# GpSimd weight-splitting path: how the rounded high part of the shared expert's weights is produced inside the attention loop, with the split helper reorganised

A Trainium2 kernel in raw Bass, reviewed for correctness before it was run.

## The reference

~~~python
import numpy as np
import jax
import jax.numpy as jnp
def _softmax(x, axis=-1):
    return jax.nn.softmax(x, axis=axis)
def _gelu(x):
    return jax.nn.gelu(x, approximate=True)
def _silu(x):
    return jax.nn.silu(x)
def _sigmoid(x):
    return jax.nn.sigmoid(x)
def _layernorm(x, axis=-1, eps=1e-05):
    m = jnp.mean(x, axis=axis, keepdims=True)
    v = jnp.var(x, axis=axis, keepdims=True)
    return (x - m) / jnp.sqrt(v + eps)
def _scatter_add(tgt, idx, src, axis=0):
    return tgt.at[idx].add(src)
def _segment_sum(src, seg, n):
    return jax.ops.segment_sum(src, seg, n)
kernel_name = 'mk_early_fusion_d1_tok_img1024_r4_e8c935'
def setup_inputs(seed: int=0):
    np.random.seed(seed)
    _w = jnp.asarray
    def _rec_inputs():
        import jax
        import jax.numpy as jnp
        _rk = jax.random.key(seed)
        x = -0.00016672 + 0.999947 * jax.random.normal(jax.random.fold_in(_rk, 1), (32, 3, 64, 64), jnp.float32)
        txt = 0.435037 + 1.14557 * jax.random.normal(jax.random.fold_in(_rk, 2), (32, 32, 256), jnp.float32)
        return (x, txt)
    x, txt = _rec_inputs()
    def _L0_tok_setup():
        import jax, jax.numpy as jnp
        import numpy as np
        PATCH = 16
        EPS = 1e-05
        def _patchify(img, p):
            B, C, H, W = img.shape
            h, w = (H // p, W // p)
            x = img.reshape(B, C, h, p, w, p)
            x = x.transpose(0, 2, 4, 1, 3, 5)
            return x.reshape(B, h, w, C * p * p)
        def _layernorm(x, gamma):
            mu = x.mean(axis=-1, keepdims=True)
            var = ((x - mu) ** 2).mean(axis=-1, keepdims=True)
            return (x - mu) * jax.lax.rsqrt(var + EPS) * gamma
        def _posemb_sincos_2d(h, w, dim, temperature=10000.0, dtype=jnp.float32):
            y, x = jnp.meshgrid(jnp.arange(h, dtype=dtype), jnp.arange(w, dtype=dtype), indexing='ij')
            omega = jnp.arange(dim // 4, dtype=dtype) / (dim // 4 - 1)
            omega = 1.0 / temperature ** omega
            y = y.reshape(-1)[:, None] * omega[None, :]
            x = x.reshape(-1)[:, None] * omega[None, :]
            return jnp.concatenate([jnp.sin(x), jnp.cos(x), jnp.sin(y), jnp.cos(y)], axis=1)
        key = jax.random.key(seed)
        k1, k2, k3, k4 = jax.random.split(key, 4)
        patch_dim = 3 * PATCH * PATCH
        dim = 256
        img = jax.random.normal(k1, (64, 3, 96, 96), dtype=jnp.float32)
        ln1_w = jax.random.uniform(k2, (patch_dim,), dtype=jnp.float32, minval=0.9, maxval=1.1)
        W = jax.random.normal(k3, (dim, patch_dim), dtype=jnp.float32) * 0.02
        ln2_w = jax.random.uniform(k4, (dim,), dtype=jnp.float32, minval=0.9, maxval=1.1)
        return {'img': img, 'ln1_w': ln1_w, 'W': W, 'ln2_w': ln2_w}
    _L0_tok_all = _L0_tok_setup()
    _L0_tok_in = {k: v for k, v in _L0_tok_all.items() if k in ('ln1_w', 'W', 'ln2_w')}
    del _L0_tok_all
    def _L0_attn_setup():
        import jax, jax.numpy as jnp
        import numpy as np
        import math
        N_HEAD = 16
        K_SPARSE = 64
        key = jax.random.key(seed)
        ks = jax.random.split(key, 12)
        B, T, C = (1, 512, 256)
        s = 0.02
        return {'x': jax.random.normal(ks[0], (B, T, C), jnp.float32), 'Wq': jax.random.normal(ks[1], (C, C), jnp.float32) * s, 'bq': jax.random.normal(ks[2], (C,), jnp.float32) * s, 'Wk': jax.random.normal(ks[3], (C, C), jnp.float32) * s, 'bk': jax.random.normal(ks[4], (C,), jnp.float32) * s, 'Wv': jax.random.normal(ks[5], (C, C), jnp.float32) * s, 'bv': jax.random.normal(ks[6], (C,), jnp.float32) * s, 'Wo': jax.random.normal(ks[7], (C, C), jnp.float32) * s, 'bo': jax.random.normal(ks[8], (C,), jnp.float32) * s, 'Wks': jax.random.normal(ks[9], (C,), jnp.float32) * s, 'bks': jax.random.normal(ks[10], (), jnp.float32) * s}
    _L0_attn_all = _L0_attn_setup()
    _L0_attn_in = {k: v for k, v in _L0_attn_all.items() if k in ('Wq', 'bq', 'Wk', 'bk', 'Wv', 'bv', 'Wo', 'bo', 'Wks', 'bks')}
    del _L0_attn_all
    def _L0_ffn_setup():
        import jax, jax.numpy as jnp
        import numpy as np
        D_MODEL = 256
        D_FF = 1024
        N_EXP = 8
        TOP_K = 2
        def _gelu(x):
            return jax.nn.gelu(x, approximate=False)
        key = jax.random.key(seed)
        ks = jax.random.split(key, 12)
        s = 0.02
        return {'x': jax.random.normal(ks[0], (4, 512, D_MODEL), dtype=jnp.float32), 'shared_w1': jax.random.normal(ks[1], (D_MODEL, D_FF), dtype=jnp.float32) * s, 'shared_b1': jnp.zeros((D_FF,), jnp.float32), 'shared_w2': jax.random.normal(ks[2], (D_FF, D_MODEL), dtype=jnp.float32) * s, 'shared_b2': jnp.zeros((D_MODEL,), jnp.float32), 'router_w': jax.random.normal(ks[3], (D_MODEL, N_EXP), dtype=jnp.float32) * s, 'router_b': jnp.zeros((N_EXP,), jnp.float32), 'exp_w1': jax.random.normal(ks[4], (N_EXP, D_MODEL, D_FF), dtype=jnp.float32) * s, 'exp_b1': jnp.zeros((N_EXP, D_FF), jnp.float32), 'exp_w2': jax.random.normal(ks[5], (N_EXP, D_FF, D_MODEL), dtype=jnp.float32) * s, 'exp_b2': jnp.zeros((N_EXP, D_MODEL), jnp.float32)}
    _L0_ffn_all = _L0_ffn_setup()
    _L0_ffn_in = {k: v for k, v in _L0_ffn_all.items() if k in ('shared_w1', 'shared_b1', 'shared_w2', 'shared_b2', 'router_w', 'router_b', 'exp_w1', 'exp_b1', 'exp_w2', 'exp_b2')}
    del _L0_ffn_all
    return {'x': x, 'txt': txt, 'L0_tok_ln1_w': _L0_tok_in['ln1_w'], 'L0_tok_W': _L0_tok_in['W'], 'L0_tok_ln2_w': _L0_tok_in['ln2_w'], 'L0_attn_Wq': _L0_attn_in['Wq'], 'L0_attn_bq': _L0_attn_in['bq'], 'L0_attn_Wk': _L0_attn_in['Wk'], 'L0_attn_bk': _L0_attn_in['bk'], 'L0_attn_Wv': _L0_attn_in['Wv'], 'L0_attn_bv': _L0_attn_in['bv'], 'L0_attn_Wo': _L0_attn_in['Wo'], 'L0_attn_bo': _L0_attn_in['bo'], 'L0_attn_Wks': _L0_attn_in['Wks'], 'L0_attn_bks': _L0_attn_in['bks'], 'L0_ffn_shared_w1': _L0_ffn_in['shared_w1'], 'L0_ffn_shared_b1': _L0_ffn_in['shared_b1'], 'L0_ffn_shared_w2': _L0_ffn_in['shared_w2'], 'L0_ffn_shared_b2': _L0_ffn_in['shared_b2'], 'L0_ffn_router_w': _L0_ffn_in['router_w'], 'L0_ffn_router_b': _L0_ffn_in['router_b'], 'L0_ffn_exp_w1': _L0_ffn_in['exp_w1'], 'L0_ffn_exp_b1': _L0_ffn_in['exp_b1'], 'L0_ffn_exp_w2': _L0_ffn_in['exp_w2'], 'L0_ffn_exp_b2': _L0_ffn_in['exp_b2']}
def reference(x, txt, L0_tok_ln1_w, L0_tok_W, L0_tok_ln2_w, L0_attn_Wq, L0_attn_bq, L0_attn_Wk, L0_attn_bk, L0_attn_Wv, L0_attn_bv, L0_attn_Wo, L0_attn_bo, L0_attn_Wks, L0_attn_bks, L0_ffn_shared_w1, L0_ffn_shared_b1, L0_ffn_shared_w2, L0_ffn_shared_b2, L0_ffn_router_w, L0_ffn_router_b, L0_ffn_exp_w1, L0_ffn_exp_b1, L0_ffn_exp_w2, L0_ffn_exp_b2):
    import jax
    import jax.numpy as jnp
    def _L0_tok_ref(img, ln1_w, W, ln2_w):
        import jax, jax.numpy as jnp
        import numpy as np
        PATCH = 16
        EPS = 1e-05
        def _patchify(img, p):
            B, C, H, W = img.shape
            h, w = (H // p, W // p)
            x = img.reshape(B, C, h, p, w, p)
            x = x.transpose(0, 2, 4, 1, 3, 5)
            return x.reshape(B, h, w, C * p * p)
        def _layernorm(x, gamma):
            mu = x.mean(axis=-1, keepdims=True)
            var = ((x - mu) ** 2).mean(axis=-1, keepdims=True)
            return (x - mu) * jax.lax.rsqrt(var + EPS) * gamma
        def _posemb_sincos_2d(h, w, dim, temperature=10000.0, dtype=jnp.float32):
            y, x = jnp.meshgrid(jnp.arange(h, dtype=dtype), jnp.arange(w, dtype=dtype), indexing='ij')
            omega = jnp.arange(dim // 4, dtype=dtype) / (dim // 4 - 1)
            omega = 1.0 / temperature ** omega
            y = y.reshape(-1)[:, None] * omega[None, :]
            x = x.reshape(-1)[:, None] * omega[None, :]
            return jnp.concatenate([jnp.sin(x), jnp.cos(x), jnp.sin(y), jnp.cos(y)], axis=1)
        patches = _patchify(img, PATCH)
        B, h, w, d = patches.shape
        x = patches.reshape(B, h * w, d)
        x = _layernorm(x, ln1_w)
        x = jnp.einsum('bnd,ed->bne', x, W)
        x = _layernorm(x, ln2_w)
        pe = _posemb_sincos_2d(h, w, x.shape[-1], dtype=x.dtype)
        return x + pe[None, :, :]
    def _L0_attn_ref(x, Wq, bq, Wk, bk, Wv, bv, Wo, bo, Wks, bks):
        import jax, jax.numpy as jnp
        import numpy as np
        import math
        N_HEAD = 16
        K_SPARSE = 64
        B, T, C = x.shape
        nh = N_HEAD
        hs = C // nh
        k_val = min(K_SPARSE, T)
        q = (x @ Wq.T + bq).reshape(B, T, nh, hs).transpose(0, 2, 1, 3)
        k = (x @ Wk.T + bk).reshape(B, T, nh, hs).transpose(0, 2, 1, 3)
        v = (x @ Wv.T + bv).reshape(B, T, nh, hs).transpose(0, 2, 1, 3)
        key_scores = x @ Wks + bks
        pos = jnp.arange(T)
        causal = pos[None, :] <= pos[:, None]
        masked = jnp.where(causal[None], key_scores[:, None, :], -jnp.inf)
        _, top_k_idx = jax.lax.top_k(masked, k_val)
        top_k_idx = jnp.minimum(top_k_idx, pos[None, :, None])
        bi = jnp.arange(B)[:, None, None, None]
        hi = jnp.arange(nh)[None, :, None, None]
        gi = top_k_idx[:, None, :, :]
        sparse_k = k[bi, hi, gi]
        sparse_v = v[bi, hi, gi]
        scale = 1.0 / math.sqrt(hs)
        logits = jnp.einsum('bhtd,bhtkd->bhtk', q, sparse_k) * scale
        probs = jax.nn.softmax(logits, axis=-1)
        out = jnp.einsum('bhtk,bhtkd->bhtd', probs, sparse_v)
        out = out.transpose(0, 2, 1, 3).reshape(B, T, C)
        return out @ Wo.T + bo
    def _L0_ffn_ref(x, shared_w1, shared_b1, shared_w2, shared_b2, router_w, router_b, exp_w1, exp_b1, exp_w2, exp_b2):
        import jax, jax.numpy as jnp
        import numpy as np
        D_MODEL = 256
        D_FF = 1024
        N_EXP = 8
        TOP_K = 2
        def _gelu(x):
            return jax.nn.gelu(x, approximate=False)
        leading = x.shape[:-1]
        d = x.shape[-1]
        xf = x.reshape(-1, d)
        T = xf.shape[0]
        h_shared = _gelu(xf @ shared_w1 + shared_b1) @ shared_w2 + shared_b2
        logits = xf @ router_w + router_b
        routing = jax.nn.softmax(logits, axis=-1)
        sel_w, sel_idx = jax.lax.top_k(routing, TOP_K)
        sel_w = sel_w / (jnp.sum(sel_w, axis=-1, keepdims=True) + 1e-09)
        combine = jnp.zeros((T, N_EXP), routing.dtype)
        combine = combine.at[jnp.arange(T)[:, None], sel_idx].add(sel_w)
        residual = jnp.zeros_like(xf)
        for e in range(N_EXP):
            h = _gelu(xf @ exp_w1[e] + exp_b1[e])
            y = h @ exp_w2[e] + exp_b2[e]
            residual = residual + combine[:, e:e + 1] * y
        out = h_shared + residual
        return out.reshape(*leading, d)
    h = _L0_tok_ref(x, L0_tok_ln1_w, L0_tok_W, L0_tok_ln2_w)
    h = jnp.concatenate([h, txt], axis=1)
    h = h + _L0_attn_ref(_layernorm(h, axis=-1), L0_attn_Wq, L0_attn_bq, L0_attn_Wk, L0_attn_bk, L0_attn_Wv, L0_attn_bv, L0_attn_Wo, L0_attn_bo, L0_attn_Wks, L0_attn_bks)
    h = h + _L0_ffn_ref(_layernorm(h, axis=-1), L0_ffn_shared_w1, L0_ffn_shared_b1, L0_ffn_shared_w2, L0_ffn_shared_b2, L0_ffn_router_w, L0_ffn_router_b, L0_ffn_exp_w1, L0_ffn_exp_b1, L0_ffn_exp_w2, L0_ffn_exp_b2)
    return h
_drawn_inputs = setup_inputs
def setup_inputs(seed=0):
    import zlib
    import numpy as np
    out = dict(_drawn_inputs(seed))
    spreads = {'L0_ffn_shared_b1': (0.0, 0.309),
     'L0_ffn_shared_b2': (0.0, 0.1),
     'L0_ffn_router_b': (0.0, 0.1),
     'L0_ffn_exp_b1': (0.0, 0.395),
     'L0_ffn_exp_b2': (0.0, 0.1)}
    factors = {'L0_attn_Wq': 8.0,
     'L0_attn_bq': 35.917,
     'L0_attn_Wk': 8.0,
     'L0_attn_bk': 64.0,
     'L0_attn_bv': 8.0,
     'L0_attn_bo': 3.175,
     'L0_attn_Wks': 64.0}
    for name, (base, spread) in spreads.items():
        noise = np.random.default_rng([zlib.crc32(name.encode()), seed]).standard_normal(out[name].shape)
        drawn = base * np.exp(spread * noise) if base else spread * noise
        out[name] = jnp.asarray(drawn.astype(out[name].dtype))
    for name, factor in factors.items():
        out[name] = (out[name] * factor).astype(out[name].dtype)
    return out
~~~

## The kernel before

This version passed the check below.

Parts that the change does not touch are left out, as marked.

~~~python
from contextlib import ExitStack
import numpy as np
import concourse.bass as bass
from concourse import mybir
F32 = mybir.dt.float32
BF16 = mybir.dt.bfloat16
F32R = mybir.dt.float32r
I32 = mybir.dt.int32
U32 = mybir.dt.uint32
ALU = mybir.AluOpType
ACT = mybir.ActivationFunctionType
AX = mybir.AxisListType
P = 128
IMAGES, CHANNELS, SIDE, PATCH = 32, 3, 64, 16
GRID = SIDE // PATCH
IMG_TOK = GRID * GRID
TXT_TOK = 32
SEQ = IMG_TOK + TXT_TOK
D = 256
KD = D // P
PD = CHANNELS * PATCH * PATCH
KP = PD // P
HEADS, HS = 16, 16
FF = 1024
KF = FF // P
EXPERTS, TOP = 8, 2
EPS = 1e-5
TOKENS = IMAGES * SEQ
TILES = TOKENS // P
ROUNDS = 4
R_IMG = IMAGES // ROUNDS
R_TOK = R_IMG * SEQ
R_TILES = R_TOK // P
UNITS = 8
SLOT_TILES = TOP * TOKENS // P + EXPERTS - 1
ALL_TILES = TILES + SLOT_TILES
FIRST = TILES // 2
SORTED = FIRST + SLOT_TILES
ORDERS = EXPERTS + 2
RING = 2
W1_AT, W2_AT = 0, KD * FF
SPLIT = W2_AT + KF * D
PIECE = 1024
KPAD = 64
def stand_alone(carrier):
    dst, src, copy = carrier
    copy(dst, src)
PRIMED = 1
def prime(engine, *sems):
    for s in sems:
        engine.sem_inc(s, PRIMED)
class Chain:
    def __init__(self, engine, sem):
        self.engine, self.sem, self.n, self.base = engine, sem, 0, 0
    def ends(self, ins):
        ins.then_inc(self.sem, 1)
        self.n += 1
        return self
    def settled(self):
        self.engine.wait_ge(self.sem, self.base + self.n)
# ... lines 61 to 68 left out
def program(nc, a, out, stop=None, dbg=None):
    ctx = ExitStack()
    with ctx:
        def sb(name, shape, dt=F32):
            return ctx.enter_context(nc.sbuf_tensor(name, shape, dt))
        def sem(name):
            return ctx.enter_context(nc.semaphore(name))
        def dram(name, shape):
            return nc.dram_tensor(name, shape, F32, kind="Internal").ap()
# ... lines 78 to 80 left out
        ps = ctx.enter_context(nc.psum_tensor("ps", [P, 8, 512], F32))
# ... lines 82 to 95 left out
        xf = sb("xf", [P, TILES, D])
        ring = sb("ring", [P, RING, 2 * SPLIT], F32R)
        b1s = sb("b1s", [P, RING, FF])
        b2s = sb("b2s", [P, RING, D])
        xn = sb("xn", [P, R_TILES, D])
        xn_t = sb("xn_t", [P, KD, R_TOK + KPAD - SEQ])
# ... lines 102 to 133 left out
        n_til = sb("n_til", [P, EXPERTS])
        one8 = sb("one8", [P, EXPERTS])
        end = sb("end", [P, EXPERTS])
        base = sb("base", [P, EXPERTS])
# ... lines 138 to 149 left out
        with ExitStack() as early:
            def sb_early(name, shape):
                return early.enter_context(nc.sbuf_tensor(name, shape, F32))
# ... lines 153 to 155 left out
            tw_t = sb_early("tw_t", [P, KP, D])
        raw = sb("raw", [P, SPLIT])
        hp = sb("hp", [P, FF])
        hg = sb("hg", [P, FF])
# ... lines 160 to 167 left out
        S = {n: sem(n) for n in (
            "c_loaded", "px_loaded", "w_loaded", "txt_loaded", "raw1_loaded", "raw2_loaded",
            "b1_0", "b1_1", "b2_0", "b2_1", "w_hi", "w_lo", "pad_set",
            "zeroed", "zero_set", "ones_set", "vec", "pool",
            "w_put", "pn_ready", "pn_tr", "pn_put", "tok_mm", "tok_taken", "tok_done",
# ... lines 173 to 180 left out
        COMBINED = [j for b in range(FIRST) for j in (b, FIRST + b)]
        block = ctx.enter_context(nc.Block())
        C_LOADS = 10
        def weights_of(o):
            if o in (0, ORDERS - 1):
                return a["shared_w1"], a["shared_w2"], a["shared_b1"], a["shared_b2"]
            return tuple(a[n][o - 1] for n in ("exp_w1", "exp_w2", "exp_b1", "exp_b2"))
        def tile_rows(dst, j):
            i, n = divmod(j, R_TILES)
            if n == 0:
                return dst[R_IMG * i:R_IMG * (i + 1), 0:IMG_TOK, :]
            b = R_IMG * i + 4 * (n - 1)
            return dst[b:b + 4, IMG_TOK:SEQ, :]
        @block.sync
        def _(sp):
            for i in range(ROUNDS):
                sp.dma_start(px[:, i], a["patches"][P * i:P * (i + 1), :]).then_inc(S["px_loaded"], 16)
            sp.dma_start(sm_tri, a["c_tri"]).then_inc(S["w_loaded"], 16)
            sp.dma_start(tw_t[:], a["tok_w"].rearrange("(k p) d -> p k d", p=P)).then_inc(S["w_loaded"], 16)
            for n, name in enumerate(("wq", "wk", "wv", "wo")):
                sp.dma_start(w_t[:, n], a[name].rearrange("(k p) d -> p k d", p=P)).then_inc(S["w_loaded"], 16)
            for i in range(ROUNDS):
                sp.dma_start(h[:, R_TILES * i + 1:R_TILES * i + 3, :],
                             a["txt"].rearrange("b s d -> (b s) d")[2 * P * i:2 * P * (i + 1)]
                             .rearrange("(n p) d -> p n d", p=P)).then_inc(S["txt_loaded"], 16)
            if stop == "tok":
                return
            own_v = own.rearrange("(t p) d -> p t d", p=P)
            for i in range(ROUNDS):
                sp.wait_ge(S["xf_kept"], PRIMED + R_TILES * (i + 1))
                sp.dma_start(own_v[:, R_TILES * i:R_TILES * (i + 1), :], xf[:, R_TILES * i:R_TILES * (i + 1), :])\
                    .then_inc(S["xf_stored"], 16)
            if stop == "attn":
                sp.wait_ge(S["xf_stored"], 16 * ROUNDS)
                return
            sp.wait_ge(S["xf_stored"], 16 * ROUNDS)
            ys_v = ys.rearrange("(t p) d -> t p d", p=P)
            rows_t = rows.rearrange("(t p) d -> t p d", p=P)
            own_t = own.rearrange("(t p) d -> t p d", p=P)
            def load(t, table, row, first=False):
                if not first:
                    sp.wait_ge(S["x_tr"], t)
                sp.dma_start(xs[:], table[bass.ds(row, 1)].rearrange("o p d -> (o p) d")).then_inc(S["xs_loaded"], 16)
            def store(n):
                sp.wait_ge(S["y_ready"], FIRST + n + 1)
                sp.dma_start(ys_v[bass.ds(n, 1)].rearrange("o p d -> (o p) d"), y[:]).then_inc(S["y_stored"], 16)
            load(0, own_t, 0, first=True)
            with sp.Fori(1, FIRST) as t:
                load(t, own_t, t)
            sp.wait_ge(S["scattered"], 16 * TOP * TILES)
            for n in range(4):
                load(FIRST + n, rows_t, n)
            with sp.Fori(4, SLOT_TILES) as n:
                load(FIRST + n, rows_t, n)
                store(n - 4)
            for n in range(4):
                load(SORTED + n, own_t, FIRST + n)
                store(SLOT_TILES - 4 + n)
            for n in range(4, FIRST):
                load(SORTED + n, own_t, FIRST + n)
            for n, j in enumerate(COMBINED):
                sp.wait_ge(S["combined"], n + 1)
                sp.dma_start(tile_rows(out, j), h[:, j, :]).then_inc(S["out_stored"], 16)
            sp.wait_ge(S["out_stored"], 16 * TILES)
        @block.gpsimd
        def _(pool):
            g = nc.gpsimd
            prime(pool, S["probs"], S["xf_kept"])
            g.memset(xf_s[:, 0, :], 0.0).then_inc(S["zero_set"], 1)
            g.memset(half[:], -0.5).then_inc(S["pool"], 1)
            g.memset(one8[:], 1.0).then_inc(S["ones_set"], 1)
            g.memset(pr[:], 0.0).then_inc(S["pool"], 1)
            g.memset(xn_t[:, :, R_TOK:], 0.0).then_inc(S["ones_set"], 1)
            g.memset(order_f[:], 0.0).then_inc(S["ones_set"], 1)
            g.memset(at_f[:], 0.0).then_inc(S["ones_set"], 1)
            W_DST = ((raw[:, W1_AT:W2_AT].rearrange("p (k f) -> p k f", k=KD), S["raw1_loaded"]),
                     (raw[:, W2_AT:SPLIT].rearrange("p (k d) -> p k d", k=KF), S["raw2_loaded"]))
            def load_raw(o, layer):
                dst, loaded = W_DST[layer]
                g.dma_start(dst, weights_of(o)[layer].rearrange("(k p) c -> p k c", p=P)).then_inc(loaded, 16)
            def load_bias(o, layer):
                dst, loaded = ((b1s, b1_loaded), (b2s, b2_loaded))[layer]
                g.dma_start(dst[:, o % RING, :], weights_of(o)[2 + layer].partition_broadcast(P))\
                    .then_inc(loaded[o % RING], 16)
            def split(piece, dst, n):
                hi = dst(0)
                g.tensor_scalar(hi, piece, 1.0, 0.0, ALU.mult, ALU.add).then_inc(S["w_hi"], 1)
                pool.wait_ge(S["w_hi"], n + 1)
                g.tensor_tensor(dst(SPLIT), piece, hi.bitcast(F32), ALU.subtract).then_inc(S["w_lo"], 1)
            PIECES = SPLIT // PIECE
            def split_layer(o, layer):
                pool.wait_ge(W_DST[layer][1], 16 * (o + 1))
                for c in range(PIECES // 2 * layer, PIECES // 2 * (layer + 1)):
                    split(raw[:, PIECE * c:PIECE * (c + 1)],
                          lambda low: ring[:, o % RING, PIECE * c + low:PIECE * (c + 1) + low], PIECES * o + c)
                pool.wait_ge(S["w_lo"], PIECES * o + PIECES // 2 * (layer + 1))
            def tell_weights(o, layer):
                pool.wait_ge((b1_loaded, b2_loaded)[layer][o % RING], 16 * (o // RING + 1))
                pool.sem_inc((S["w1_ready"], S["w2_ready"])[layer], 1)
            for o in range(RING):
                for layer in range(2):
                    load_bias(o, layer)
            def inverse_root(n, k):
                pool.wait_ge(S["ve_ready"], k)
                g.tensor_tensor(rstd[:, 0:n], ve[:, 0:n], half[:, 0:n], ALU.pow).then_inc(S["rstd_ready"], 1)
            pool.wait_ge(S["pool"], 2)
            inverse_root(4, 1)
            inverse_root(4, 2)
            if stop == "tok":
                return
            pool.wait_ge(S["tok_done"], 1)
            for layer in range(2):
                load_raw(0, layer)
            with pool.Fori(0, ROUNDS) as i:
                inverse_root(R_TILES, 2 * i + 3)
                pool.wait_ge(S["xn_ready"], R_TILES * (i + 1))
                for n in range(R_TILES):
                    h_n = h[:, bass.ds(R_TILES * i + n, 1), :].rearrange("p o d -> p (o d)")
                    g.tensor_tensor(h_n, h_n, bo[:], ALU.add).then_inc(S["hb_ready"], 1)
                for u in range(UNITS):
                    pool.wait_ge(S["recip"], UNITS * i + u + 1)
                    if u >= 2:
                        pool.wait_ge(S["pr_tr"], PRIMED + UNITS * i + u - 1)
                    else:
                        pool.wait_ge(S["pr_tr"], PRIMED + UNITS * i)
                    b = u % 2
                    g.tensor_tensor(pr[:, b, :, 0:SEQ], lg[:, b],
                                    rs[:, b].unsqueeze(2).broadcast_to([2 * SEQ, 8, SEQ]), ALU.mult)\
                        .then_inc(S["probs"], 1)
                inverse_root(R_TILES, 2 * i + 4)
                for layer in range(2):
                    pool.wait_ge(W_DST[layer][1], 16)
                split(raw[:, bass.ds(PIECE * i, PIECE)], lambda low: ring[:, 0, bass.ds(PIECE * i + low, PIECE)], i)
                for n in range(R_TILES):
                    pool.wait_ge(S["xf_ready"], PRIMED + R_TILES * i + n + 1)
                    g.tensor_copy(xf[:, bass.ds(R_TILES * i + n, 1), :].rearrange("p o d -> p (o d)"), xf_s[:, n, :])\
                        .then_inc(S["xf_kept"], 1)
            pool.wait_ge(S["w_lo"], PIECES)
            for layer in range(2):
                tell_weights(0, layer)
                load_raw(1, layer)
            pool.wait_ge(S["zeroed"], 16)
            pool.wait_ge(S["slots_ready"], 1)
            pool.wait_ge(S["xf_kept"], PRIMED + TILES)
            for j in range(TILES):
                for c in range(TOP):
                    g.indirect_dma_start(rows, bass.IndirectOffsetOnAxis(slot_i[:, c, j:j + 1], 0),
                                         xf[:, j, :], None).then_inc(S["scattered"], 16)
            for o in range(1, ORDERS):
                for layer in range(2):
                    if o >= RING:
                        gone = (S["hp_ready"], S["y_ready"])[layer]
                        if o == RING:
                            pool.wait_ge(gone, (2 - layer) * FIRST)
                        else:
                            e_ = o - RING - 1
                            done = pool.value_load(free_i[0:1, 1 - layer, e_:e_ + 1], min_val=FIRST,
                                                   max_val=2 * ALL_TILES)
                            pool.wait_ge(gone, done)
                            g.tensor_tensor(pad[0:1, o:o + 1], half[0:1, 0:1], half[0:1, 1:2], ALU.add)\
                                .then_inc(S["pad_set"], 1)
                        load_bias(o, layer)
                    split_layer(o, layer)
                    tell_weights(o, layer)
                    if o + 1 < ORDERS:
                        load_raw(o + 1, layer)
            pool.wait_ge(S["y_stored"], 16 * SLOT_TILES)
            for n, j in enumerate(COMBINED):
                if n >= 2:
                    pool.wait_ge(S["combined"], n - 1)
                for c in range(TOP):
                    g.indirect_dma_start(yr[:, n % 2, c, :], None, ys,
                                         bass.IndirectOffsetOnAxis(slot_i[:, c, j:j + 1], 0))\
                        .then_inc(yr_loaded[n % 2], 16)
        @block.scalar
        def _(act):
            s = nc.scalar
            prime(act, S["pt_put"], S["xf_put"])
            for dst, src in ((ident, a["c_ident"]), (vcols, a["vcols"]), (small, a["c_small"]),
                             (parity, a["c_parity"]), (pos, a["c_pos"]), (attn_bias, a["c_bias"]),
                             (ln2_w, a["ln2_w"].partition_broadcast(P)), (bo, a["bo"].partition_broadcast(P)),
                             (rb, a["rb"].partition_broadcast(P)), (rw, a["rw"].rearrange("(k p) e -> p k e", p=P))):
                act.dma_start(dst[:], src).then_inc(S["c_loaded"], 16)
            act.wait_ge(S["zero_set"], 1)
            act.dma_start(rows.rearrange("(t p) d -> p t d", p=P)[:],
                          xf_s[:, 0, :].unsqueeze(1).broadcast_to([P, SLOT_TILES, D])).then_inc(S["zeroed"], 16)
            if stop == "tok":
                return
            act.wait_ge(S["ones_set"], 3)
            with act.Fori(0, ROUNDS) as i:
                def xn_tile(n):
                    act.wait_ge(S["xn_tr"], R_TILES * i + n + 1)
                    src = ps[:, 4 + n, 0:KD * P].rearrange("p (k c) -> p k c", k=KD)
                    for k in range(KD):
                        dst = xn_t[:, k, 0:R_TOK].rearrange("p (b t) -> p b t", t=SEQ)
                        if n == 0:
                            o = s.copy(dst[:, :, 0:IMG_TOK], src[:, k].rearrange("p (b t) -> p b t", t=IMG_TOK))
                        else:
                            o = s.copy(dst[:, 4 * (n - 1):4 * n, IMG_TOK:],
                                       src[:, k].rearrange("p (b t) -> p b t", t=TXT_TOK))
                        o.then_inc(S["xn_put"], 1)
                for n in range(R_TILES):
                    xn_tile(n)
                for k in range(KD):
                    act.wait_ge(S["proj"], 4 * i + 2 + k + 1)
                    s.activation(k_t[:, k, :], ps[:, 2 + k, 0:R_TOK], ACT.Identity, bias=vcols[:, 8 + k:9 + k])\
                        .then_inc(S["proj_put"], 1)
                for n in range(2):
                    act.wait_ge(S["v_mm"], 2 * i + n + 1)
                    s.copy(v[:, 4 * n:4 * n + 4, :].rearrange("p b c -> p (b c)"), ps[:, 6 + n, :])\
                        .then_inc(S["v_put"], 1)
                def exps(u):
                    act.wait_ge(S["shifted"], UNITS * i + u + 1)
# ... lines 394 to 412 left out
            if stop == "attn":
                return
            def x_evac(t):
                act.wait_ge(S["x_tr"], t + 1)
# ... lines 417 to 446 left out
        def _(dve):
# ... lines 448 to 458 left out
            ch.settled()
            e.tensor_scalar(ve[:], mv[:, :, 1], EPS, None, ALU.add).then_inc(S["ve_ready"], 1)
            dve.wait_ge(S["w_loaded"], 16 * 6)
            ch.ends(e.tensor_copy(tri[:], sm_tri))
            dve.wait_ge(S["c_loaded"], 16 * C_LOADS)
            for k in range(KP):
                e.tensor_scalar(tw_t[:, k, :], tw_t[:, k, :], vcols[:, k:k + 1], None, ALU.mult)\
                    .then_inc(S["w_put"], 1)
            dve.wait_ge(S["rstd_ready"], 1)
            for i in range(ROUNDS):
                e.tensor_scalar(pn[:, i, :], px[:, i, :], mv[:, i, 0:1], rstd[:, i:i + 1], ALU.subtract, ALU.mult)\
                    .then_inc(S["pn_ready"], 1)
            for k in range(KP):
# ... lines 472 to 480 left out
            ch.settled()
            e.tensor_scalar(ve[:], mv[:, :, 1], EPS, None, ALU.add).then_inc(S["ve_ready"], 1)
            dve.wait_ge(S["rstd_ready"], 2)
            for i in range(ROUNDS):
                ch.ends(e.tensor_scalar(h[:, R_TILES * i, :], ps[:, 1 + i, 0:D], mv[:, i, 0:1], rstd[:, i:i + 1],
                                        ALU.subtract, ALU.mult))
            ch.settled()
            for i in range(ROUNDS):
                ch.ends(e.tensor_tensor(h[:, R_TILES * i, :], h[:, R_TILES * i, :], ln2_w[:], ALU.mult))
            ch.settled()
            for i in range(ROUNDS):
                ch.ends(e.tensor_tensor(h[:, R_TILES * i, :], h[:, R_TILES * i, :], pos[:], ALU.add))
            ch.settled()
            e.memset(ones[:], 1.0).then_inc(S["tok_done"], 1)
            if stop == "tok":
                return
            dve.wait_ge(S["txt_loaded"], 16 * ROUNDS)
            dve.wait_ge(S["zeroed"], 16)
            first = ch.n
            def tile_of(buf, t):
                return buf[:, bass.ds(t, 1), :].rearrange("p o d -> p (o d)")
            def norm(i, k, dst, signal):
                ch.settled_alone(spare)
                for n in range(R_TILES):
# ... lines 505 to 508 left out
                ch.settled()
                e.tensor_scalar(ve[:, 0:R_TILES], mv[:, 0:R_TILES, 1], EPS, None, ALU.add).then_inc(S["ve_ready"], 1)
                dve.wait_ge(S["rstd_ready"], k)
                for n in range(R_TILES):
                    e.tensor_scalar(dst(n), tile_of(h, R_TILES * i + n), mv[:, n, 0:1], rstd[:, n:n + 1],
                                    ALU.subtract, ALU.mult).then_inc(S[signal], 1)
            per = 2 * 2 * R_TILES + 2 * UNITS + KD * 2 + R_TILES + 16
            with dve.Fori(0, ROUNDS) as i:
                ch.loop(i, first, per)
                norm(i, 2 * i + 3, lambda n: xn[:, n, :], "xn_ready")
                for k in range(KD):
                    dve.wait_ge(S["proj"], 4 * i + k + 1)
                    for par in range(2):
                        e.tensor_scalar(qx[:, k, :, par, :],
                                        ps[:, k, 0:R_TOK].rearrange("p (b q) -> p b q", q=SEQ), vcols[:, 6 + k:7 + k],
                                        parity[:, 2 + par:3 + par], ALU.add, ALU.mult).then_inc(S["proj_put"], 1)
                def shift(u):
                    b = u % 2
# ... lines 527 to 531 left out
                    e.tensor_tensor(lg[:, b], ps[0:2 * SEQ, u % 4, 0:8 * SEQ].rearrange("p (n k) -> p n k", k=SEQ),
                                    attn_bias[:].unsqueeze(1).broadcast_to([2 * SEQ, 8, SEQ]), ALU.add)\
                        .then_inc(S["logits"], 1)
                    dve.wait_ge(S["logits"], UNITS * i + u + 1)
                    ch.ends(e.reduce_max(mx[:, b], lg[:, b], AX.X))
                    ch.settled()
                    e.tensor_tensor(lg[:, b], lg[:, b], mx[:, b].unsqueeze(2).broadcast_to([2 * SEQ, 8, SEQ]),
                                    ALU.subtract).then_inc(S["shifted"], 1)
                def denominators(u):
# ... lines 541 to 545 left out
                def select(g):
                    dve.wait_ge(S["av"], PRIMED + UNITS * i + 4 * g + 4)
                    for k in range(KD):
# ... lines 549 to 551 left out
                        ch.ends(e.tensor_scalar(odd, o2[:, :, 1, :],
                                                parity[:, 1:2], vcols[:, 10 + k:11 + k], ALU.mult, ALU.add))
                        ch.settled()
                        for dst, at_q, n_q in (
                                (o_t[:, k, 0, 4 * IMG_TOK * g:4 * IMG_TOK * (g + 1)], 0, IMG_TOK),
                                (o_t[:, k, 1 + g, :], IMG_TOK, TXT_TOK)):
                            e.scalar_tensor_tensor(
                                dst.rearrange("p (b q) -> p b q", b=4), o2[:, :, 0, at_q:at_q + n_q], parity[:, 0:1],
                                odd[:, :, at_q:at_q + n_q], ALU.mult, ALU.add).then_inc(S["o_put"], 1)
                shift(0)
                for u in range(1, UNITS):
# ... lines 563 to 569 left out
                for n in range(R_TILES):
                    dve.wait_ge(S["wo_mm"], R_TILES * i + n + 1)
                    ch.ends(e.tensor_tensor(tile_of(h, R_TILES * i + n), ps[:, n, 0:D],
                                            tile_of(h, R_TILES * i + n), ALU.add))
                dve.wait_ge(S["xf_kept"], PRIMED + R_TILES * i)
                norm(i, 2 * i + 4, lambda n: xf_s[:, n, :], "xf_ready")
                def step(ins):
                    ch.ends(ins)
# ... lines 578 to 580 left out
                step(e.tensor_tensor(g_lg[:], ps[:, 3, 0:R_TILES * EXPERTS].rearrange("p (n e) -> p n e", e=EXPERTS),
                                     rb[:].unsqueeze(1).broadcast_to(R8), ALU.add))
                step(e.reduce_max(g_red[:], g_lg[:], AX.X))
                e.tensor_tensor(g_lg[:], g_lg[:], g_red[:].unsqueeze(2).broadcast_to(R8), ALU.subtract)\
                    .then_inc(S["rt_lg"], 1)
                dve.wait_ge(S["rt_exp"], i + 1)
                step(e.reduce_sum(g_red[:], g_exp[:], AX.X))
                step(e.reciprocal(g_rec[:], g_red[:]))
                step(e.tensor_tensor(g_prob[:], g_exp[:], g_rec[:].unsqueeze(2).broadcast_to(R8), ALU.mult))
                stand_alone(spare)
                for n in range(R_TILES):
                    ch.ends(e.max(g_max[:, n], g_prob[:, n]))
                ch.settled_alone(spare)
                for n in range(R_TILES):
                    ch.ends(e.max_index(g_idx[:, n], g_max[:, n], g_prob[:, n]))
                step(e.tensor_tensor(g_red[:], g_max[:, :, 0], g_max[:, :, 1], ALU.add))
                step(e.tensor_scalar(g_red[:], g_red[:], 1e-9, None, ALU.add))
                ch.ends(e.tensor_copy(g_idf[:], g_idx[:, :, 0:TOP]))
                step(e.reciprocal(g_rec[:], g_red[:]))
                ch.ends(e.tensor_tensor(gate[:, bass.ds(R_TILES * i, R_TILES), :], g_max[:, :, 0:TOP],
                                        g_rec[:].unsqueeze(2).broadcast_to([P, R_TILES, TOP]), ALU.mult))
                for c in range(TOP):
                    e.tensor_tensor(pick[:, c, bass.ds(R_TILES * i, R_TILES), :],
                                    small[:, 43:43 + EXPERTS].unsqueeze(1).broadcast_to(R8),
                                    g_idf[:, :, c:c + 1].broadcast_to(R8), ALU.is_equal).then_inc(S["cnt_ready"], 1)
                ch.settled()
                dve.wait_ge(S["cnt_ready"], TOP * (i + 1))
            ch.leave(first, per, ROUNDS)
            if stop == "attn":
                return
            dve.wait_ge(S["cnt_ready"], TOP * ROUNDS)
            e.tensor_tensor(cnt[:], pick[:, 0], pick[:, 1], ALU.add).then_inc(S["cnt_ready"], 1)
            dve.wait_ge(S["rank_mm"], 1)
            ch.ends(e.tensor_copy(n_e[:], ps[:, 7, 0:EXPERTS]))
            ch.settled()
            ch.ends(e.tensor_tensor(n_cmp[:], n_e[:].unsqueeze(2).broadcast_to([P, EXPERTS, TILES]),
                                    small[:, 0:TILES].unsqueeze(1).broadcast_to([P, EXPERTS, TILES]), ALU.is_gt))
            ch.settled()
            ch.ends(e.reduce_sum(n_til[:], n_cmp[:], AX.X))
            ch.settled()
            ch.ends(e.tensor_scalar(n_til[:], n_til[:], 1.0, None, ALU.max))
            ch.settled()
            ch.ends(e.tensor_tensor_scan(end[:], one8[:], n_til[:], 0.0, ALU.mult, ALU.add))
            ch.settled()
            ch.ends(e.tensor_tensor(base[:], end[:], n_til[:], ALU.subtract))
            ch.settled()
            ch.ends(e.tensor_scalar(base[:], base[:], float(P), None, ALU.mult))
            ch.settled()
            ch.ends(e.tensor_tensor(where[:], ps[:, 6, 0:TILES * EXPERTS].rearrange("p (t e) -> p t e", e=EXPERTS),
                                    base[:].unsqueeze(1).broadcast_to([P, TILES, EXPERTS]), ALU.add))
            ch.settled()
            for c in range(TOP):
                ch.ends(e.tensor_tensor(wsel[:], where[:], pick[:, c], ALU.mult))
                ch.settled()
                ch.ends(e.reduce_sum(slot_f[:, c], wsel[:], AX.X))
                ch.settled()
            e.tensor_copy(slot_i[:], slot_f[:]).then_inc(S["slots_ready"], 1)
            ch.ends(e.tensor_tensor(
                t_cmp[:], small[0:1, 12:12 + SLOT_TILES].unsqueeze(2).broadcast_to([1, SLOT_TILES, EXPERTS - 1]),
                end[0:1, 0:EXPERTS - 1].unsqueeze(1).broadcast_to([1, SLOT_TILES, EXPERTS - 1]), ALU.is_ge))
            ch.settled()
            dve.wait_ge(S["ones_set"], 4)
            ch.ends(e.reduce_sum(order_f[:, FIRST:SORTED], t_cmp[:], AX.X))
            ch.ends(e.tensor_tensor(t_alt[:], t_cmp[:], small[0:1, 51:50 + EXPERTS].unsqueeze(1)
                                    .broadcast_to([1, SLOT_TILES, EXPERTS - 1]), ALU.mult))
            ch.settled()
            ch.ends(e.reduce_sum(at_f[:, FIRST:SORTED], t_alt[:], AX.X))
            ch.settled()
            ch.ends(e.tensor_scalar(at_f[:, FIRST:SORTED], at_f[:, FIRST:SORTED], -1.0, 1.0, ALU.mult, ALU.add))
            ch.ends(e.tensor_scalar(order_f[:, FIRST:SORTED], order_f[:, FIRST:SORTED], 1.0, None, ALU.add))
            ch.ends(e.tensor_scalar(order_f[:, SORTED:], order_f[:, SORTED:], float(ORDERS - 1), None, ALU.add))
            ch.ends(e.tensor_scalar(at_f[:, SORTED:], at_f[:, SORTED:], float((ORDERS - 1) % RING), None, ALU.add))
            ch.ends(e.tensor_scalar(free_f[:], end[0:1, :], float(FIRST), None, ALU.add))
            ch.settled()
            ch.ends(e.tensor_scalar(need[:], order_f[:], 1.0, None, ALU.add))
            ch.ends(e.tensor_copy(at[:], at_f[:]))
            ch.ends(e.tensor_scalar(free_i[:, 1, :], free_f[:], 2.0, None, ALU.mult))
            ch.settled()
            e.tensor_copy(free_i[:, 0, :], free_f[:]).then_inc(S["slots_ready"], 1)
            dve.wait_ge(S["slots_ready"], 2)
            def slot_of(t):
                return dve.value_load(at[0:1, bass.ds(t, 1)], min_val=0, max_val=RING - 1)
            def x_evac(t):
                dve.wait_ge(S["x_high"], t + 1)
# ... lines 665 to 667 left out
            def bias1(t, started=True):
                s_ = slot_of(t)
                for n in range(2):
# ... lines 671 to 673 left out
                    e.tensor_tensor(hp[:, 512 * n:512 * (n + 1)], ps[:, n, :],
                                    b1s[:, bass.ds(s_, 1), 512 * n:512 * (n + 1)]
                                    .rearrange("p o f -> p (o f)"), ALU.add).then_inc(S["hp_ready"], 1)
            def h_evac(t):
                for n in range(2):
# ... lines 679 to 682 left out
            def bias2(t):
                s_ = slot_of(t)
                dve.wait_ge(S["l2"], t + 1)
                e.tensor_tensor(y[:], ps[:, 4, 0:D], b2s[:, bass.ds(s_, 1), :]
                                .rearrange("p o f -> p (o f)"), ALU.add).then_inc(S["y_ready"], 1)
            def shared_out(t, h_j):
                ch.settled()
                bias2(t)
                dve.wait_ge(S["y_ready"], t + 1)
                ch.ends(e.tensor_tensor(h_j, h_j, y[:], ALU.add))
            def sorted_out(t):
                dve.wait_ge(S["y_stored"], 16 * (t - FIRST))
                bias2(t)
            def combine(n):
# ... lines 697 to 699 left out
                ch.ends(e.scalar_tensor_tensor(h[:, j, :], yr[:, n % 2, 0, :], gate[:, j, 0:1], h[:, j, :],
                                               ALU.mult, ALU.add))
                ch.settled()
                e.scalar_tensor_tensor(h[:, j, :], yr[:, n % 2, 1, :], gate[:, j, 1:2], h[:, j, :],
                                       ALU.mult, ALU.add).then_inc(S["combined"], 1)
            x_evac(0)
            bias1(0, started=False)
# ... lines 707 to 743 left out
        def _(pe):
# ... lines 745 to 761 left out
            if stop == "tok":
                return
            pe.wait_ge(S["tok_done"], 1)
            with pe.Fori(0, ROUNDS) as i:
# ... lines 766 to 857 left out
            if stop == "attn":
                return
            pe.wait_ge(S["cnt_ready"], TOP * ROUNDS + 1)
            pe.wait_ge(S["ones_set"], 3)
            last = t_.matmul(ps[:, 6, 0:TILES * EXPERTS], tri[:], cnt[:].rearrange("p t e -> p (t e)"),
                             start=True, stop=False)
            for j in range(TILES - 1):
                last = t_.matmul(ps[:, 6, EXPERTS * (j + 1):EXPERTS * TILES].rearrange("p (t e) -> p t e", e=EXPERTS),
                                 ones[:], cnt[:, j:j + 1, :].broadcast_to([P, TILES - 1 - j, EXPERTS]),
                                 start=False, stop=j == TILES - 2)
            for j in range(TILES):
# ... lines 869 to 878 left out
            def slot_of(t):
                return pe.value_load(at[0:1, bass.ds(t, 1)], min_val=0, max_val=RING - 1)
            def in_parts(dst, hi, lo, w, chunks):
                parts = ((lo, 0), (hi, SPLIT), (hi, 0))
                for c, (x_part, low) in enumerate(parts):
                    for k in range(chunks):
                        ins = t_.matmul(dst, x_part[:, k, :], w(k, low), start=(c, k) == (0, 0),
                                        stop=(c, k) == (2, chunks - 1))
                return ins
            def weights(s_, w_at, n):
                return ring[:, bass.ds(s_, 1), w_at:w_at + n].rearrange("p o f -> p (o f)")
            def need_of(t):
                return pe.value_load(need[0:1, bass.ds(t, 1)], min_val=1, max_val=ORDERS)
            def layer1(t):
                n_w = need_of(t)
# ... lines 894 to 897 left out
                for n in range(2):
                    in_parts(ps[:, n, :], x_hi, x_lo,
                             lambda k, low: weights(s_, W1_AT + FF * k + 512 * n + low, 512), KD)\
                        .then_inc(S["l1"], 1)
            def h_transpose(t):
# ... lines 903 to 909 left out
            def layer2(t):
# ... lines 911 to 914 left out
                pe.wait_ge(S["y_ready"], t)
                in_parts(ps[:, 4, 0:D], h_hi, h_lo, lambda k, low: weights(s_, W2_AT + D * k + low, D), KF)\
                    .then_inc(S["l2"], 1)
            x_transpose(0, first=True)
# ... lines 919 to 935 left out
_NAMES = {"txt": "txt", "ln2_w": "L0_tok_ln2_w", "bo": "L0_attn_bo",
# ... lines 937 to 939 left out
def constants():
# ... lines 941 to 956 left out
    return {"c_ident": np.eye(P, dtype=f), "c_bias": np.tile(bias, (2, 1)), "c_parity": parity, "c_small": small,
            "c_pos": np.tile(pe, (P // IMG_TOK, 1)),
            "c_tri": (np.arange(P)[:, None] < np.arange(P)[None, :]).astype(f)}
def laid_out(inputs):
    x = np.asarray(inputs["x"]).reshape(IMAGES, CHANNELS, GRID, PATCH, GRID, PATCH)
    turned = {"tok_w": "L0_tok_W", "wq": "L0_attn_Wq", "wk": "L0_attn_Wk", "wv": "L0_attn_Wv", "wo": "L0_attn_Wo"}
    vectors = ("L0_tok_ln1_w", "L0_attn_bq", "L0_attn_bk", "L0_attn_bv")
    return {"patches": np.ascontiguousarray(x.transpose(0, 2, 4, 1, 3, 5)).reshape(IMAGES * IMG_TOK, PD),
            "vcols": np.ascontiguousarray(
                np.concatenate([np.asarray(inputs[n]).reshape(-1, P) for n in vectors], 0).T),
            **{k: np.ascontiguousarray(np.asarray(inputs[n]).T) for k, n in turned.items()}}
def build(nc, inputs, **kw):
    arrays, aps = {}, {}
    given = {k: np.ascontiguousarray(inputs[v]) for k, v in _NAMES.items()}
    for name, arr in {**given, **laid_out(inputs), **constants()}.items():
        arrays[f"in_{name}"] = arr
        aps[name] = nc.dram_tensor(f"in_{name}", arr.shape, mybir.dt.from_np(arr.dtype), kind="ExternalInput").ap()
    out = nc.dram_tensor("out_0", (IMAGES, SEQ, D), F32, kind="ExternalOutput").ap()
    program(nc, aps, out, **kw)
    return arrays
def kernel(**inputs):
    import concourse.bacc as bacc
# ... lines 979 to 981 left out
    r = run_bass_kernel_spmd(nc, [arrays], core_ids=[0])
    return r.results[0]["out_0"]
~~~

## The change

The GpSimd engine splits each fp32 expert weight into a float32r high part and a float32r remainder, so that three matmul passes recover close to fp32 accuracy. The change keeps the remainder step in a helper, `low_part`, and lets each caller write the high part itself. Inside the attention loop over `ROUNDS`, the high part now comes from an elementwise multiply of the raw piece by a broadcast column of ones. For the later weight sets, `split_layer` keeps the multiply-and-add form.

~~~diff
--- before.py
+++ after.py
@@ -261,19 +261,21 @@
             def load_bias(o, layer):
                 dst, loaded = ((b1s, b1_loaded), (b2s, b2_loaded))[layer]
                 g.dma_start(dst[:, o % RING, :], weights_of(o)[2 + layer].partition_broadcast(P))\
                     .then_inc(loaded[o % RING], 16)
-            def split(piece, dst, n):
+            def low_part(piece, dst, n):
                 hi = dst(0)
-                g.tensor_scalar(hi, piece, 1.0, 0.0, ALU.mult, ALU.add).then_inc(S["w_hi"], 1)
                 pool.wait_ge(S["w_hi"], n + 1)
                 g.tensor_tensor(dst(SPLIT), piece, hi.bitcast(F32), ALU.subtract).then_inc(S["w_lo"], 1)
             PIECES = SPLIT // PIECE
             def split_layer(o, layer):
                 pool.wait_ge(W_DST[layer][1], 16 * (o + 1))
                 for c in range(PIECES // 2 * layer, PIECES // 2 * (layer + 1)):
-                    split(raw[:, PIECE * c:PIECE * (c + 1)],
-                          lambda low: ring[:, o % RING, PIECE * c + low:PIECE * (c + 1) + low], PIECES * o + c)
+                    def dst(low):
+                        return ring[:, o % RING, PIECE * c + low:PIECE * (c + 1) + low]
+                    piece = raw[:, PIECE * c:PIECE * (c + 1)]
+                    g.tensor_scalar(dst(0), piece, 1.0, 0.0, ALU.mult, ALU.add).then_inc(S["w_hi"], 1)
+                    low_part(piece, dst, PIECES * o + c)
                 pool.wait_ge(S["w_lo"], PIECES * o + PIECES // 2 * (layer + 1))
             def tell_weights(o, layer):
                 pool.wait_ge((b1_loaded, b2_loaded)[layer][o % RING], 16 * (o // RING + 1))
                 pool.sem_inc((S["w1_ready"], S["w2_ready"])[layer], 1)
@@ -309,9 +311,13 @@
                         .then_inc(S["probs"], 1)
                 inverse_root(R_TILES, 2 * i + 4)
                 for layer in range(2):
                     pool.wait_ge(W_DST[layer][1], 16)
-                split(raw[:, bass.ds(PIECE * i, PIECE)], lambda low: ring[:, 0, bass.ds(PIECE * i + low, PIECE)], i)
+                piece = raw[:, bass.ds(PIECE * i, PIECE)]
+                g.tensor_tensor(ring[:, 0, bass.ds(PIECE * i, PIECE)], piece,
+                                one8[:, 0:1].broadcast_to([P, PIECE]), ALU.mult)\
+                    .then_inc(S["w_hi"], 1)
+                low_part(piece, lambda low: ring[:, 0, bass.ds(PIECE * i + low, PIECE)], i)
                 for n in range(R_TILES):
                     pool.wait_ge(S["xf_ready"], PRIMED + R_TILES * i + n + 1)
                     g.tensor_copy(xf[:, bass.ds(R_TILES * i + n, 1), :].rearrange("p o d -> p (o d)"), xf_s[:, n, :])\
                         .then_inc(S["xf_kept"], 1)
~~~

## The check

The check is the build for the chip, then a run in the instruction-level simulator with its race detector on. The run must end, and the outputs must be finite and agree with the reference within bounds. The ways it can end:

A. it passes
B. a data race: two accesses to the same memory (SBUF, PSUM or DRAM) that nothing orders, a PSUM bank conflict among them
C. a semaphore race: a wait that different increments can meet, or an increment or clear that is not ordered with a wait and can change what the wait sees
D. deadlock or hang: instructions wait on each other for ever, whether the build finds the cycle, the simulator stops, or the run times out
E. NaN or inf turns up in an output or on the way
F. wrong values: finite, but they differ from the reference by more than the check allows
G. a read of memory that was never written or still holds another tile's data, or an access out of bounds
H. the build refuses the kernel: no space, an operand or instruction that the hardware rules do not allow, or a check of the builder such as low-precision accumulation
I. the chip stops the program with an error

## The review, before the run

**New read of `one8` (highest risk).** The loop now reads `one8[:, 0:1]` on GpSimd. Its only visible writer is `g.memset(one8[:], 1.0).then_inc(S["ones_set"], 1)`, and GpSimd never waits on `ones_set`. Program order alone is a weak argument on this engine, so an ordering must be found elsewhere. Two exist.

- The memsets are issued as `xf_s`, `half`, `one8`, `pr`. `pool.wait_ge(S["pool"], 2)` needs the increment of the `pr` memset, which comes after the `one8` memset on the same in-order engine.
- ScalarE runs `act.wait_ge(S["ones_set"], 3)` before its loop, and `one8` is the first of those increments. ScalarE's exponentials feed the denominators, and GpSimd waits on `S["recip"]` for all eight units of a trip before it reaches the split.

Each core also writes and reads the same 16 partitions of `one8`. The tensor is allocated in the outer context before the `early` stack, so `raw`, `hp` and `hg` cannot take its bytes. The later scan on VectorE only reads it.

**`w_hi` and `w_lo` counts.** `SPLIT` is 2·1024 + 8·256 = 4096, so `PIECES` is 4, which equals `ROUNDS`.
- In the loop, each trip adds one to `w_hi`, and `low_part(..., i)` waits for `i + 1`: 1, 2, 3, 4.
- For `o = 1`, `split_layer` passes `n = 4 + c`, so the waits are 5 to 8. The pattern continues by 4 per order.
- `w_lo` still gains one per piece, and `pool.wait_ge(S["w_lo"], PIECES)` after the loop still needs 4.
- Both semaphores are raised only by GpSimd. Moving the high-part instruction out of the helper neither drops nor doubles an increment.

**High part before remainder.** The subtraction reads `hi.bitcast(F32)` after `pool.wait_ge(S["w_hi"], n + 1)`. The new multiply carries that increment, so the read after write is still closed by a wait.

**`raw` and `ring`.** The loads are waited for by `pool.wait_ge(W_DST[layer][1], 16)` before the multiply, as before. `load_raw(1, layer)` overwrites `raw` only after `w_lo` reaches 4. Each of those increments follows the subtraction that read the piece, and that subtraction follows the multiply. TensorE sees slot 0 only after `tell_weights(0, layer)`, which follows the same wait.

**Indices.** `bass.ds(PIECE * i, PIECE)` in `ring[:, 0, ...]` covers 0 to 4095 over four trips, the same bytes that `dst(0)` names. `dst(SPLIT)` covers 4096 to 8191 of a row of 8192. In `split_layer` the nested `dst` is called within its own iteration, so late binding of `c` does no harm. The old `split` name has no remaining caller in the GpSimd block.

**Operand rules.** All operands are in SBUF with fp32 inputs and a float32r output. The remainder step is already a GpSimd `tensor_tensor` with that dtype combination and register-held offsets. A zero-step broadcast input on a GpSimd `tensor_tensor` is also already in use, for `rs` in the probabilities multiply. The Trainium skill's VectorE page states the different-quadrant hang for VectorE instructions; this one runs on GpSimd, and both inputs start at partition 0.

**Numerics.** Multiplying by 1.0 gives the same value as multiplying by 1.0 and adding 0.0, apart from the sign of zero. Rounding then depends on the float32r output, which the remainder already uses on this opcode. If this opcode rounded differently, the remainder would still be taken from the stored high part.

**Time.** By the Trainium skill's GPSIMD page, a two-input op costs about 2.6 cycles per element, so 1024 elements take a little over 2 µs, four times. No wait depends on that speed.

The place deserving the least trust is the `one8` read, because its ordering is indirect. Second is whether a `tensor_tensor` multiply rounds into float32r exactly as the `tensor_scalar` did.

Chances: A 93%, B 2%, C 0.5%, D 0.5%, E 0.5%, F 1.5%, G 0.5%, H 1.2%, I 0.3%.

Forecast: A

## The result

The version passed the check.

## An earlier try

An earlier version of this change was refused by the build:

~~~text
AssertionError: tensor_tensor on nc.gpsimd: max with in0 dt.float32, in1 dt.float32 and out dt.float32r has no Pool-engine datapath: with a floating-point out the Pool engine runs only pow, or add, subtract and mult on floating-point inputs (neuron-cc: NCC_IBIR766 "the Pool engine only supports pow/add/subtract/mult for float TensorTensor", or NCC_IXCG966 / NCC_IXCG083 when in0 is a 32- or 64-bit integer); use nc.vector.tensor_tensor
  line 986, in kernel: arrays = build(nc, inputs)
  line 980, in build: program(nc, aps, out, **kw)
  line 245, in program: @block.gpsimd
  line 316, in _: g.tensor_tensor(ring[:, 0, bass.ds(PIECE * i, PIECE)], piece, piece, ALU.max)\
~~~

From that version to this one:

~~~diff
--- before.py
+++ after.py
@@ -307,19 +307,20 @@
                         pool.wait_ge(S["pr_tr"], PRIMED + UNITS * i)
                     b = u % 2
                     g.tensor_tensor(pr[:, b, :, 0:SEQ], lg[:, b],
                                     rs[:, b].unsqueeze(2).broadcast_to([2 * SEQ, 8, SEQ]), ALU.mult)\
                         .then_inc(S["probs"], 1)
                 inverse_root(R_TILES, 2 * i + 4)
                 for layer in range(2):
                     pool.wait_ge(W_DST[layer][1], 16)
                 piece = raw[:, bass.ds(PIECE * i, PIECE)]
-                g.tensor_tensor(ring[:, 0, bass.ds(PIECE * i, PIECE)], piece, piece, ALU.max)\
+                g.tensor_tensor(ring[:, 0, bass.ds(PIECE * i, PIECE)], piece,
+                                one8[:, 0:1].broadcast_to([P, PIECE]), ALU.mult)\
                     .then_inc(S["w_hi"], 1)
                 low_part(piece, lambda low: ring[:, 0, bass.ds(PIECE * i + low, PIECE)], i)
                 for n in range(R_TILES):
                     pool.wait_ge(S["xf_ready"], PRIMED + R_TILES * i + n + 1)
                     g.tensor_copy(xf[:, bass.ds(R_TILES * i + n, 1), :].rearrange("p o d -> p (o d)"), xf_s[:, n, :])\
                         .then_inc(S["xf_kept"], 1)
             pool.wait_ge(S["w_lo"], PIECES)
             for layer in range(2):
                 tell_weights(0, layer)
~~~

## Why

The change replaces one GpSimd instruction inside the `ROUNDS` loop and moves its increment out of a helper. Five places carried the risk.

**The operation itself.** The earlier try decides this point. It used `piece, piece, ALU.max` and the build refused it: with a floating-point out, "the Pool engine runs only pow, or add, subtract and mult on floating-point inputs". The message names the same dtypes as this version, two `dt.float32` inputs and a `dt.float32r` output. Between the two versions only the second input and the operation differ. `ALU.mult` is in the list and `ALU.max` is not. The kernel's other two-input arithmetic printed on this engine keeps to that list: `pow` in `inverse_root`, `subtract` in `low_part`, `mult` for the probabilities, `add` for `bo` and for `pad`.

**The new read of `one8`.** GpSimd writes it once with `g.memset(one8[:], 1.0).then_inc(S["ones_set"], 1)` and never waits on `ones_set`. The `pr` memset follows it on the same queue and raises `S["pool"]`, and `pool.wait_ge(S["pool"], 2)` needs both increments of that semaphore. A second path goes through `act.wait_ge(S["ones_set"], 3)` and the attention units back to `S["recip"]`. Part of that path is in lines left out. The race detector raised nothing, but the run does not show which path satisfied it. The printed code writes `one8` nowhere else, and the scan on VectorE only reads it.

**The `w_hi` counts.** `SPLIT` is 2·1024 + 8·256 = 4096 and `PIECE` is 1024, so `PIECES` is 4, the same as `ROUNDS`. Each trip raises `w_hi` once and waits for `i + 1`, so the waits are 1 to 4. For `o = 1`, `split_layer` waits for 5 to 8.

Two slips were close by; neither was run.
- If the increment had been lost in the move, `low_part` in trip 0 would wait for `w_hi` ≥ 1. The only other printed increments are in `split_layer`, which runs on the same engine after the loop, so GpSimd would hang.
- If the old `tensor_scalar` had also stayed in the helper, `w_hi` would rise twice per trip. The wait for 2 in trip 1 would already be met by trip 0, and the subtraction would no longer be ordered behind its own high part.

**Reuse of `raw` and `ring`.** The multiply follows `pool.wait_ge(W_DST[layer][1], 16)`. The next load into `raw` follows `pool.wait_ge(S["w_lo"], PIECES)`, and each of those four increments belongs to a subtraction that waited for its multiply. `tell_weights(0, layer)` comes after the same wait, so slot 0 is announced only when both parts are complete.

**Numerics.** Multiplying by 1.0 leaves the value alone, and the float32r output sets what is stored. The remainder is `piece` minus the stored high part, so a different rounding direction would be made good. The outputs agreed with the reference within bounds.

**Not settled.** No run compares the high part bit for bit with that of the `tensor_scalar` form. A store that kept every fp32 bit would make the remainder zero, and the size of the margin to the bound is not shown. Whether the new form is faster or slower is also not shown.

## On a chip

A simulator pass leaves open whether GpSimd's multiply rounds into float32r on silicon as the simulator models it; nothing shown settles that. The `one8` read is less doubtful: the Trainium skill's "GPSIMD Engine Reference" states that core k serves partitions 16k to 16k+15 of every instruction, and here each core reads only the partitions it wrote itself.

## The review in hindsight

The forecast was right. The decisive steps were the `w_hi` count of 1 to 4 in the loop and 5 to 8 for `o = 1`, and the search for an order behind the `one8` read, which has no direct wait.

On the operation, the review argued from neighbours: "The remainder step is already a GpSimd `tensor_tensor` with that dtype combination", and a broadcast multiply on the same engine. Together they cover `mult` and the float32r output, and the build accepted the pair. The earlier try shows that the dtype precedent alone would not have been enough, since `ALU.max` with the same dtypes was refused.

One step is looser than it reads: "the remainder would still be taken from the stored high part." That covers a different rounding, but not a store that keeps all fp32 bits, where the remainder becomes zero and the split does nothing. The existing subtraction is weak evidence here, because it writes only the small remainder. The run ended within bounds, so the gap did no harm to the forecast.

## What to carry to other kernels

When an instruction on GpSimd is replaced by another form, check the operation as well as the dtypes: with a floating-point output its `tensor_tensor` takes only pow, or add, subtract and mult on floating-point inputs, and max is refused at build. When an instruction that carries a semaphore increment moves out of a helper, recount increments against waits for every caller and every trip. When a tensor gains a new reader, find the wait that puts its write first, even if the tensor is a constant set once, and do not rest on same-queue order alone.
